# A change to a kernel

A Trainium2 kernel in raw Bass. Each change is traced through the code before it is run; then its result is given, and at the end why.

## The inputs

The reference program's inputs, by name, type and shape:

~~~text
L0_attn_x: float32 [8, 512, 128]
L0_attn_Wq: float32 [128, 128]
L0_attn_bq: float32 [128]
L0_attn_Wk: float32 [128, 128]
L0_attn_bk: float32 [128]
L0_attn_Wv: float32 [128, 128]
L0_attn_bv: float32 [128]
L0_attn_temperature: float32 [16, 1, 1]
L0_ffn_wqkv: float32 [2, 128, 1536]
L0_ffn_q_scale: float32 [2, 64]
L0_ffn_k_scale: float32 [2, 64]
L0_ffn_wo: float32 [2, 512, 128]
L0_ffn_ln_g: float32 [2, 128]
L0_ffn_ln_b: float32 [2, 128]
L0_ffn_w1: float32 [2, 128, 682]
L0_ffn_b1: float32 [2, 682]
L0_ffn_w2: float32 [2, 341, 128]
L0_ffn_b2: float32 [2, 128]
L0_c: float32 [8, 128]
L0_wmod: float32 [128, 768]
~~~

## The kernel

This version passes the check below. Parts that the changes do not touch are left out, as marked.

~~~python
from contextlib import ExitStack
import numpy as np
import concourse.bass as bass
from concourse import mybir
F32 = mybir.dt.float32
F32R = mybir.dt.float32r
BF16 = mybir.dt.bfloat16
ALU = mybir.AluOpType
ACT = mybir.ActivationFunctionType
AX = mybir.AxisListType
P = 128
B, T, D = 8, 512, 128
J = T // P
HA, DA = 16, 8
HQ = 4
L = 2
H, DH, W = 8, 64, 64
INNER = H * DH
PAIRS = H // 2
NW = T // W
HID = (D * 4 * 2) // 3
CH = [P, P, HID - 2 * P]
LN_EPS = 1e-5
NORM_MIN2 = 1e-24
SHIFT2 = 2.0 ** 20
MASKED = -3.0e38
A_BANKS = 4
A_UNITS = [(hh, j, q) for hh in range(HQ) for j in range(J) for q in range(HQ)]
A_ORDER = ["xT", "qT", "k", "v"] + A_UNITS
A_USE = {s: i for i, s in enumerate(A_ORDER)}
A_PER = len(A_ORDER) // A_BANKS
B_BANKS = 3
AT_UNITS = [(p, g) for p in range(PAIRS) for g in range(2)]
NU = len(AT_UNITS)
def b_order():
    out = [("x2T", 0), ("x2T", 1)]
    for l in range(L):
# ... lines 38 to 42 left out
        for n in range(len(AT_UNITS) + 2):
# ... lines 44 to 47 left out
            if n >= 2:
                out.append(("av", l, n - 2))
        out += [("wo", l), ("tok", l), ("lnT", l)]
        for c in range(3):
            out += [("gate", l, c), ("up", l, c)]
        out.append(("w2", l))
    return out + [("yT",)]
B_ORDER = b_order()
B_USE = {s: i for i, s in enumerate(B_ORDER)}
assert len(A_ORDER) % A_BANKS == 0 and len(B_ORDER) % B_BANKS == 0
B_PER = len(B_ORDER) // B_BANKS
GROUPS = [(hh, j) for hh in range(HQ) for j in range(J)]
E_RING = 3
N_W = 6
N_COLS = 2 + 3 * L + 6 * L + B
A_CHAIN = 2 + 3 + 2 + len(GROUPS)
B_CHAIN = (2 + 3) * (1 + L) + 3 * L
def build(nc, x, wmod, wqkv1, wqkv, wo, w1, w2, cols_in, rows_in_, rotary, out):
    with ExitStack() as ctx:
        def sb(name, shape, dt=F32):
            return ctx.enter_context(nc.sbuf_tensor(name, shape, dt))
        def sem(name):
            return ctx.enter_context(nc.semaphore(name))
# ... lines 71 to 89 left out
        ident = sb("ident", [P, P])
        ident_h = sb("ident_h", [P, P], BF16)
        mask = sb("mask", [P, 8 * 2 * W], BF16)
        x_sb = sb("x_sb", [P, 2, J, D])
        stats, mv = sb("stats", [P, J, 6]), sb("mv", [P, J, 2])
        var_e, logs, rstd0, tmp4 = (sb(n, [P, J]) for n in ("var_e", "logs", "rstd0", "tmp4"))
        qT = sb("qT", [D, J, P])
        hi, lo = sb("hi", [P, 2, J, D], F32R), sb("lo", [P, 2, J, D], F32R)
        k_rows = sb("k_rows", [P, HQ, HQ, T], F32R)
        v_rows = sb("v_rows", [P, HQ, T], F32R)
        neg_max = sb("neg_max", [P, len(A_UNITS)])
        z = sb("z", [P, len(A_UNITS)])
        rz = sb("rz", [P, len(A_UNITS)])
        E = sb("E", [P, E_RING, HQ, T])
        kf = E[:, 0, 0:2, :].rearrange("p n (j f) -> p n j f", j=J)
        hT = E[:, 0, 2, :].rearrange("p (j n) -> p j n", j=J)
        xn = E[:, 0, 3, :].rearrange("p (j f) -> p j f", j=J)
        qz = sb("qz", [P, HQ, J, HQ, 32])
        xn2 = sb("xn2", [P, J, D])
        stats2, mv2 = sb("stats2", [P, J, 6]), sb("mv2", [P, J, 2])
        var2, logs2, rstd02, tmp2 = (sb(n, [P, J]) for n in ("var2", "logs2", "rstd02", "tmp2"))
        y = sb("y", [D, T])
        hs = sb("hs", [D, T])
        sq = sb("sq", [P, 2, INNER])
        sinp = sb("sinp", [P, 2, INNER])
        work = sb("work", [P, 2 * J * INNER])
        qk = work[:, :].rearrange("p (i w n) -> p i w n", i=J, w=2)
        v_al = work[:, 0:J * INNER].rearrange("p (i n) -> p i n", i=J)
# ... lines 118 to 129 left out
        gated = hn
        wmod_sb = work[:, 0:6 * D]
        banks = [ctx.enter_context(nc.psum_tensor(f"bank{n}", [P, 512], F32)) for n in range(8)]
        O_BANK = banks[4]
        k_scr = nc.dram_tensor("k_scr", (HQ, HQ, 4, DA, T), F32)
        v_scr = nc.dram_tensor("v_scr", (HQ, HQ, 4, DA, T), F32)
# ... lines 136 to 140 left out
        x_loaded = sem("x_loaded")
# ... lines 142 to 157 left out
        b_var, b_log, b_rstd = sem("b_var"), sem("b_log"), sem("b_rstd")
# ... lines 159 to 171 left out
        out_ready = sem("out_ready")
        stored = sem("stored")
# ... lines 174 to 177 left out
        credited = a_free + b_free + [rows_in, av_done, parts_out, o_read, stored, ss_ready, rot_sum]
        def passed(eng, s, n):
            eng.wait_ge(s, n + 1)
        def a_take(pe, b, step):
# ... lines 182 to 191 left out
        def b_take(pe, b, step, *read):
            k, n = b_at(step)
            need = {k: n}
            for other in read:
                kk, m = b_at(other)
                need[kk] = max(need.get(kk, 0), m + 1)
            for kk, m in need.items():
                passed(pe, b_free[kk], b * B_PER + m)
            return banks[5 + k], b_full[k]
        def b_see(eng, b, step):
            k, n = b_at(step)
            eng.wait_ge(b_full[k], b * B_PER + n + 1)
            return banks[5 + k], b_free[k]
        def b_done(eng, b, *steps):
            need = {}
            for step in steps:
                k, n = b_at(step)
                need[k] = max(need.get(k, 0), n + 1)
            for k, n in need.items():
                passed(eng, b_free[k], b * B_PER + n)
        def stand(eng):
            eng.wait_ge(s_setup, 1)
        def y_done(eng, b, l, half):
# ... lines 215 to 222 left out
        def _(sp):
            def load(dst, src, s=s_w):
                sp.dma_start(dst, src).then_inc(s, 16)
            load(cols[:], cols_in, s_c)
            load(wmod_sb, wmod, s_c)
            load(wqkv1_sb[:], wqkv1)
            load(rows[:], rows_in_.partition_broadcast(P))
            load(wqkv_sb[:], wqkv)
            load(wo_sb[:], wo)
            load(w1_sb[:], w1)
            load(w2_sb[:], w2)
            for l in range(L):
                load(rot[:, l], rotary, s_rot)
            sp.wait_ge(s_mask_done, 1)
            load(mask[W:P], mask[0:W], s_mask_both)
            def a_load(b):
                stand(sp)
                passed(sp, stored, 16 * b)
                sp.dma_start(x_sb[:, b % 2], x[b].rearrange("(p j) f -> p j f", j=J)).then_inc(x_loaded, 16)
            def a_parts(b):
                passed(sp, rows_in, b * 16 * (HQ + 1))
                for n, (scr, parts) in enumerate(((k_scr, (hi, hi, lo, lo)), (v_scr, (hi, lo, hi, lo)))):
                    sp.wait_ge(parts_ready, b * 2 + n + 1)
                    for t, part in enumerate(parts):
                        sp.dma_start(scr[:, :, t].rearrange("q h d s -> (q h) d s"),
                                     part[:, n].rearrange("p j f -> p (j f)").bitcast(F32)).then_inc(parts_out, 16)
                passed(sp, parts_out, b * 16 * 8 + 16 * 8)
                passed(sp, av_done, b * len(GROUPS))
                for hh in range(HQ):
                    sp.dma_start(k_rows[32 * hh:32 * hh + 32, hh].bitcast(F32),
                                 k_scr[:, hh].rearrange("q t d s -> (t d) q s")).then_inc(rows_in, 16)
                sp.dma_start(v_rows[:].bitcast(F32), v_scr[:].rearrange("q h t d s -> (h t d) q s")).then_inc(rows_in, 16)
            def b_shift_v(b, l):
                b_done(sp, b, ("v", l, J - 1))
                sp.dma_start(v_sh[W:P, :, :], v_al[0:W, :, :]).then_inc(v_shifted, 16)
                sp.dma_start(v_sh[0:W, 1:J, :], v_al[W:P, 0:J - 1, :]).then_inc(v_shifted, 16)
            def b_store(b):
                sp.wait_ge(out_ready, b + 1)
                sp.dma_start(out[b].rearrange("(p j) f -> p j f", j=J), gated).then_inc(stored, 16)
            with sp.Fori(0, B) as b:
                a_load(b)
                a_parts(b)
                for l in range(L):
                    b_shift_v(b, l)
                b_store(b)
            passed(sp, stored, 16 * B)
        @block.gpsimd
        def _(pool):
            pool.memset(ident[:], 0.0).then_inc(s_zero, 1)
# ... lines 272 to 286 left out
            def b_rotary(b, l, n):
                i, w = divmod(n, 2)
                b_done(pool, b, ("qk"[w], l, i))
                pool.tensor_tensor(qk[:, i, w, :], qk[:, i, w, :], sinp[:, n % 2, :], ALU.add).then_inc(rot_sum, 1)
            def b_probs(b, l, u):
                pool.wait_ge(rz2_ready, (b * L + l) * NU + u + 1)
                pool.tensor_tensor(pr[:, u % 2], pr[:, u % 2],
                                   rz2[:, u, :].unsqueeze(2).broadcast_to([P, 4, 2 * W]),
# ... lines 295 to 302 left out
        def _(act):
            act.wait_ge(s_c, 32)
            act.activation(cT[:, 1, :], c_col, ACT.Exp, scale=-1.0).then_inc(s_silexp, 1)
            act.wait_ge(s_setup, 1)
            act.wait_ge(s_w, 16 * N_W)
            def a_prep(b):
                act.wait_ge(a_var, b + 1)
                act.activation(logs[:], var_e[:], ACT.Ln).then_inc(a_log, 1)
                act.wait_ge(a_log, b + 1)
                act.activation(rstd0[:], logs[:], ACT.Exp, scale=-0.5).then_inc(a_rstd, 1)
                stand(act)
                bank, free = a_see(act, b, "xT")
                act.activation(hT, bank[:].rearrange("p (j n) -> p j n", j=J), ACT.Identity,
                               scale=mod_col[:, b, 0:1], bias=mod_col[:, b, 1:2]).then_inc(free, 1)
                bank, free = a_see(act, b, "qT")
                act.activation(qT[:], bank[:].rearrange("p (j n) -> p j n", j=J), ACT.Identity,
                               bias=bq_col).then_inc(free, 1)
            def a_exp(b, n):
                g, q = divmod(n, HQ)
                bank, free = a_see(act, b, A_UNITS[n])
                act.wait_ge(max_ready, b * len(A_UNITS) + n + 1)
                if q == 0:
                    passed(act, av_done, b * len(GROUPS) + max(g - E_RING + 1, 0))
                act.activation(E[:, g % E_RING, q, :], bank[:], ACT.Exp, bias=neg_max[:, n:n + 1],
                               accum_out=z[:, n:n + 1]).then_inc(free, 1)
            def b_rsqrt(b, n):
                act.wait_ge(b_var, b * (1 + L) + n + 1)
                act.activation(logs2[:], var2[:], ACT.Ln).then_inc(b_log, 1)
                act.wait_ge(b_log, b * (1 + L) + n + 1)
                act.activation(rstd02[:], logs2[:], ACT.Exp, scale=-0.5).then_inc(b_rstd, 1)
            def b_enter(b):
                b_rsqrt(b, 0)
                y_rows = y[:].rearrange("f (p j) -> f j p", j=J)
                for n in range(2):
                    stand(act)
                    bank, free = b_see(act, b, ("x2T", n))
                    act.activation(y_rows[:, 2 * n:2 * n + 2], bank[:, 0:2 * P].rearrange("p (j n) -> p j n", j=2),
                                   ACT.Identity, scale=mod_col[:, b, 2:3],
                                   bias=mod_col[:, b, 3:4]).then_inc(free, 1)
            def b_shift(b, l, half):
                y_done(act, b, l, half)
                act.activation(hs[0:W, :], y[0:W, :], ACT.Copy).then_inc(hs_low, 1)
            def b_square(b, l, n):
                i, w = divmod(n, 2)
                bank, _ = b_see(act, b, ("qk"[w], l, i))
                passed(act, ss_ready, (b * L + l) * 2 * J + max(n - 1, 0))
                act.activation(sq[:, n % 2], bank[:], ACT.Square).then_inc(sq_ready, 1)
            def b_norm(b, l):
                act.wait_ge(ss_all, b * L + l + 1)
                act.activation(nlog[:], ss[:], ACT.Ln).then_inc(ss_log, 1)
                act.wait_ge(ss_log, b * L + l + 1)
                act.activation(rn[:], nlog[:], ACT.Exp, scale=-0.5).then_inc(ss_rsqrt, 1)
            def b_heads(b, l, i):
                bank, _ = b_see(act, b, ("qT", l, i))
                act.activation(q_bd[0:W, :, 2 * i:2 * i + 2, 0, :],
                               bank[:].rearrange("p (c w t) -> p c w t", c=PAIRS, w=2)[0:W],
                               ACT.Copy).then_inc(q_low, 1)
                bank, free = b_see(act, b, ("kT", l, i))
                act.activation(kT[:, :, W + P * i:W + P * i + P], bank[:].rearrange("p (c t) -> p c t", c=PAIRS),
                               ACT.Copy).then_inc(free, 1)
            def b_values(b, l, i):
                bank, free = b_see(act, b, ("v", l, i))
                act.activation(v_al[:, i, :], bank[:], ACT.Copy).then_inc(free, 1)
            def b_exp(b, l, u):
                bank, free = b_see(act, b, ("sim", l, u))
                act.wait_ge(max2, (b * L + l) * NU + u + 1)
                if u >= 2:
                    b_see(act, b, ("pT", l, u - 2))
# ... lines 371 to 374 left out
            def b_probsT(b, l, u):
                bank, free = b_see(act, b, ("pT", l, u))
                if u >= 2:
                    b_see(act, b, ("av", l, u - 2))
                act.activation(prT[:, u % 2], bank[:].rearrange("p (w n) -> p w n", w=4), ACT.Copy).then_inc(free, 1)
            def b_ln(b, l):
                b_rsqrt(b, 1 + l)
                bank, free = b_see(act, b, ("lnT", l))
                act.activation(h2T, bank[:], ACT.Identity, scale=lng_col[l], bias=lnb_col[l]).then_inc(free, 1)
            def b_gelu(b, l, k):
                bank, free = b_see(act, b, ("gate", l, k))
                if k == 2:
                    b_done(act, b, ("up", l, 0))
                act.activation(gel[k % 2][0:CH[k]], bank[0:CH[k]], ACT.Gelu,
                               bias=b1_col[l][1][k]).then_inc(free, 1)
            with act.Fori(0, B) as b:
                a_prep(b)
                for n in range(len(A_UNITS)):
                    a_exp(b, n)
                b_enter(b)
                for l in range(L):
                    b_shift(b, l, 0)
                    for n in range(2 * J):
                        b_square(b, l, n)
                    b_norm(b, l)
                    for i in range(J):
                        b_heads(b, l, i)
                    for i in range(J):
                        b_values(b, l, i)
                    for u in range(NU + 1):
                        if u < NU:
                            b_exp(b, l, u)
                        if u >= 1:
                            b_probsT(b, l, u - 1)
                    b_shift(b, l, 1)
                    b_ln(b, l)
                    for k in range(3):
                        b_gelu(b, l, k)
        @block.vector
        def _(dve):
            def chained(s, per):
                state = [0, 0]
# ... lines 417 to 466 left out
            dve.wait_ge(s_mask_both, 16)
            dve.tensor_scalar(bk_bc, bk_bc, temp_col, None, ALU.mult).then_inc(s_setup, 1)
            dve.wait_ge(s_setup, 1)
            def var_of(src, stats, mv, var, link, ready):
                for j in range(J):
                    last = dve.bn_stats(stats[:, j, :], src[:, j, :])
                link(last)
                dve.tensor_copy(var, ident[:, 0:J])
                for j in range(J):
                    last = dve.bn_aggr(mv[:, j, :], stats[:, j, :])
                link(last)
                dve.tensor_scalar(var, mv[:, :, 1], LN_EPS, None, ALU.add).then_inc(ready, 1)
            def newton(v, r, t, link):
                link(dve.scalar_tensor_tensor(t, v, -0.5, r, ALU.mult, ALU.mult))
                link(dve.tensor_tensor(t, t, r, ALU.mult))
                link(dve.scalar_tensor_tensor(r, t, 1.5, r, ALU.add, ALU.mult))
            def normalize(dst, src, mv, rstd):
                for j in range(J):
                    last = dve.tensor_scalar(dst[:, j, :], src[:, j, :], mv[:, j, 0:1], rstd[:, j:j + 1],
                                             ALU.subtract, ALU.mult)
                return last
            def a_ln(b):
                a_start(b)
                stand(dve)
                dve.wait_ge(x_loaded, 16 * b + 16)
                xb = x_sb[:, b % 2]
                var_of(xb, stats, mv, var_e[:], a_link, a_var)
                dve.wait_ge(a_rstd, b + 1)
                newton(var_e[:], rstd0[:], tmp4[:], a_link)
                normalize(xn, xb, mv, rstd0).then_inc(xn_ready, 1)
            def a_split(b):
                for n, step in enumerate("kv"):
                    bank, free = a_see(dve, b, step)
                    src = bank[:].rearrange("p (j f) -> p j f", j=J)
                    if n == 0:
                        passed(dve, parts_out, b * 16 * 8)
                        dve.scalar_tensor_tensor(kf[:, n], src, temp_col,
                                                 bk_bc.unsqueeze(1).broadcast_to([P, J, D]),
                                                 ALU.mult, ALU.add).then_inc(free, 1)
                    else:
                        dve.tensor_tensor(kf[:, n], src, bv_bc.unsqueeze(1).broadcast_to([P, J, D]),
                                          ALU.add).then_inc(free, 1)
                    a_done(dve, b, step)
                    a_link(dve.tensor_copy(hi[:, n], kf[:, n]))
                    dve.tensor_tensor(lo[:, n], kf[:, n], hi[:, n].bitcast(F32), ALU.subtract).then_inc(parts_ready, 1)
            def a_max(b, n):
                bank, _ = a_see(dve, b, A_UNITS[n])
                dve.tensor_reduce(neg_max[:, n:n + 1], bank[:], AX.X, ALU.max, negate=True).then_inc(max_ready, 1)
            def a_weigh(b, g):
                hh, j = GROUPS[g]
                a_done(dve, b, A_UNITS[HQ * g + HQ - 1])
                a_link(dve.reciprocal(rz[:, HQ * g:HQ * g + HQ], z[:, HQ * g:HQ * g + HQ]))
                if g == 0:
                    a_done(dve, b, "qT")
                dve.tensor_tensor(qz[:, hh, j, :, DA * hh:DA * hh + DA],
                                  qT[:, j, :].rearrange("p (q h d) -> p q h d", q=HQ, h=HQ)[:, :, hh, :],
                                  rz[:, HQ * g:HQ * g + HQ].unsqueeze(2).broadcast_to([P, HQ, DA]),
                                  ALU.mult).then_inc(qz_ready, 1)
            def a_residual(b):
                passed(dve, av_done, b * len(GROUPS) + len(GROUPS))
                dve.tensor_tensor(xn, O_BANK[:].rearrange("p (j f) -> p j f", j=J),
                                  gate_bc[:, 0, b, :].unsqueeze(1).broadcast_to([P, J, D]),
                                  ALU.mult).then_inc(o_read, 1)
                passed(dve, o_read, b + 1)
                xb = x_sb[:, b % 2]
                dve.tensor_tensor(xb, xb, xn, ALU.add).then_inc(x2_ready, 1)
                a_end()
            def b_enter(b):
                b_start(b)
                stand(dve)
                dve.wait_ge(x2_ready, b + 1)
                xb = x_sb[:, b % 2]
                var_of(xb, stats2, mv2, var2[:], b_link, b_var)
                dve.wait_ge(b_rstd, b * (1 + L) + 1)
                newton(var2[:], rstd02[:], tmp2[:], b_link)
                normalize(xn2, xb, mv2, rstd02).then_inc(xn2_ready, 1)
            def b_shift(b, l, half):
                y_done(dve, b, l, half)
                dve.tensor_copy(hs[W:P, 1:T], y[W:P, 0:T - 1]).then_inc(hs_up, 1)
            def b_rotate(b, l, n):
                i, w = divmod(n, 2)
                k = (b * L + l) * 2 * J + n
                dve.wait_ge(sq_ready, k + 1)
                bank, free = b_see(dve, b, ("qk"[w], l, i))
                dve.tensor_tensor(qk[:, i, w, :].rearrange("p (h d) -> p h d", h=H),
                                  bank[:].rearrange("p (h d) -> p h d", h=H),
                                  rot[:, l, i, w, 0, :].unsqueeze(1).broadcast_to([P, H, DH]), ALU.mult)
                passed(dve, rot_sum, (b * L + l) * 2 * J + max(n - 1, 0))
                dve.tensor_tensor(sinp[:, n % 2, :].rearrange("p (h a r) -> p h a r", h=H, a=2),
                                  bank[:].rearrange("p (h a r) -> p h a r", h=H, a=2)[:, :, ::-1, :],
                                  rot[:, l, i, w, 1, :].rearrange("p (a r) -> p a r", a=2).unsqueeze(1)
                                  .broadcast_to([P, H, 2, 32]), ALU.mult).then_inc(free, 1)
                dve.tensor_reduce(ss[:, i, w, :], sq[:, n % 2, :].rearrange("p (h d) -> p h d", h=H),
                                  AX.X, ALU.add).then_inc(ss_ready, 1)
            def b_norm(b, l):
                passed(dve, ss_ready, (b * L + l + 1) * 2 * J)
                dve.tensor_scalar(ss[:], ss[:], NORM_MIN2, SHIFT2, ALU.max, ALU.mult).then_inc(ss_all, 1)
                dve.wait_ge(ss_rsqrt, b * L + l + 1)
                newton(ss[:], rn[:], nt[:], b_link)
                for i in range(J):
                    passed(dve, rot_sum, (b * L + l) * 2 * J + 2 * i + 2)
                    v = qk[:, i].rearrange("p w (h d) -> p (w h) d", h=H)
                    dve.tensor_tensor(v, v, rn[:, i].rearrange("p w h -> p (w h)").unsqueeze(2)
                                      .broadcast_to([P, 2 * H, DH]), ALU.mult).then_inc(qk_ready, 1)
            def b_heads(b, l, i):
                bank, free = b_see(dve, b, ("qT", l, i))
                dve.wait_ge(q_low, (b * L + l) * J + i + 1)
                dve.tensor_copy(q_bd[W:P, :, 2 * i:2 * i + 2, 1, :],
                                bank[:].rearrange("p (c w t) -> p c w t", c=PAIRS, w=2)[W:P]).then_inc(free, 1)
            def b_pad_v(b, l):
                b_see(dve, b, ("v", l, 0))
                dve.memset(v_sh[0:W, 0, :], 0.0).then_inc(v_pad, 1)
            def b_max(b, l, u):
                bank, _ = b_see(dve, b, ("sim", l, u))
                dve.tensor_reduce(neg2[:, u, :], bank[:].rearrange("p (w n) -> p w n", w=4), AX.X, ALU.max,
                                  negate=True).then_inc(max2, 1)
            def b_sums(b, l, u):
                b_done(dve, b, ("sim", l, u))
                dve.reciprocal(rz2[:, u, :], z2[:, u, :]).then_inc(rz2_ready, 1)
            def b_heads_out(b, l, u):
# ... lines 587 to 590 left out
                dve.tensor_copy(dst[0:W], src[0:W, :, 0, :])
                dve.tensor_copy(dst[W:P], src[W:P, :, 1, :]).then_inc(free, 1)
            def b_residual(b, l):
                bank, free = b_see(dve, b, ("wo", l))
                y_read(dve, b, l, 0)
                dve.tensor_tensor(y[:], bank[:], y[:], ALU.add).then_inc(free, 1)
            def y_read(dve, b, l, half):
                dve.wait_ge(hs_low, (b * L + l) * 2 + half + 1)
                dve.wait_ge(hs_up, (b * L + l) * 2 + half + 1)
            def b_ln(b, l):
                stand(dve)
                bank, free = b_see(dve, b, ("tok", l))
                src = bank[:].rearrange("p (j f) -> p j f", j=J)
                var_of(src, stats2, mv2, var2[:], b_link, b_var)
                dve.wait_ge(b_rstd, b * (1 + L) + 2 + l)
                newton(var2[:], rstd02[:], tmp2[:], b_link)
                normalize(hn, src, mv2, rstd02).then_inc(free, 1)
            def b_up(b, l, k):
                bank, free = b_see(dve, b, ("up", l, k))
                b_done(dve, b, ("gate", l, k))
                dve.scalar_tensor_tensor(up[k][0:CH[k]], bank[0:CH[k]], b1_col[l][0][k],
                                         gel[k % 2][0:CH[k]], ALU.add, ALU.mult).then_inc(free, 1)
            def b_down(b, l):
                bank, free = b_see(dve, b, ("w2", l))
                y_read(dve, b, l, 1)
                dve.scalar_tensor_tensor(y[:], bank[:], b2_col[l], y[:], ALU.add, ALU.add).then_inc(free, 1)
            def b_out(b):
                bank, free = b_see(dve, b, ("yT",))
                passed(dve, stored, 16 * b)
                dve.tensor_tensor(gated, bank[:].rearrange("p (j f) -> p j f", j=J),
                                  gate_bc[:, 1, b, :].unsqueeze(1).broadcast_to([P, J, D]),
                                  ALU.mult).then_inc(free, 1)
                b_done(dve, b, ("yT",))
                dve.tensor_tensor(gated, gated, x_sb[:, b % 2], ALU.add).then_inc(out_ready, 1)
                b_end()
            with dve.Fori(0, B) as b:
                a_ln(b)
                a_split(b)
                for n in range(len(A_UNITS) + 2):
                    if n < len(A_UNITS):
                        a_max(b, n)
                    if n >= 5 and (n - 5) % HQ == 0:
                        a_weigh(b, (n - 5) // HQ)
                a_residual(b)
                b_enter(b)
                for l in range(L):
                    b_shift(b, l, 0)
                    for n in range(2 * J):
                        b_rotate(b, l, n)
                    b_norm(b, l)
                    for i in range(J):
                        b_heads(b, l, i)
                    b_pad_v(b, l)
                    for u in range(NU + 2):
                        if u < NU:
                            b_max(b, l, u)
                        if 1 <= u <= NU:
                            b_sums(b, l, u - 1)
                        if u >= 2:
                            b_heads_out(b, l, u - 2)
                    b_residual(b, l)
                    b_shift(b, l, 1)
                    b_ln(b, l)
                    for k in range(3):
                        b_up(b, l, k)
                    b_down(b, l)
                b_out(b)
        @block.tensor
        def _(pe):
            pe.wait_ge(s_c, 32)
            pe.wait_ge(s_sil, 1)
# ... lines 662 to 672 left out
            pe.wait_ge(s_ident, 2)
            def a_transpose(b):
                pe.wait_ge(xn_ready, b + 1)
                bank, full = a_take(pe, b, "xT")
                for j in range(J):
                    last = pe.transpose(bank[:, P * j:P * (j + 1)], xn[:, j, :], ident[:])
                last.then_inc(full, 1)
            def a_project(b):
                a_done(pe, b, "xT")
                bank, full = a_take(pe, b, "qT")
                pe.matmul(bank[:], wq_sb, E[:, 0, 2, :], start=True, stop=True).then_inc(full, 1)
                for step, w in (("k", wk_sb), ("v", wv_sb)):
                    bank, full = a_take(pe, b, step)
                    for j in range(J):
                        last = pe.matmul(bank[:, D * j:D * (j + 1)], hT[:, j, :], w, start=True, stop=True)
                    last.then_inc(full, 1)
            def a_scores(b, n):
                hh, j, q = A_UNITS[n]
                if n == 0:
                    passed(pe, rows_in, (b + 1) * 16 * (HQ + 1))
                bank, full = a_take(pe, b, A_UNITS[n])
                pe.matmul(bank[:], k_rows[:, hh, q, P * j:P * (j + 1)], v_rows[:, q, :],
                          start=True, stop=True).then_inc(full, 1)
            def a_values(b, g):
                hh, j = GROUPS[g]
                pe.wait_ge(qz_ready, b * len(GROUPS) + g + 1)
                if g == 0:
                    passed(pe, o_read, b)
                for q in range(HQ):
                    last = pe.matmul(O_BANK[32 * q:32 * q + 32, :], qz[:, hh, j, q, :], E[:, g % E_RING, q, :],
                                     start=(g == 0), stop=(g == len(GROUPS) - 1))
                last.then_inc(av_done, 1)
            def b_enter(b):
                pe.wait_ge(xn2_ready, b + 1)
                for n in range(2):
                    bank, full = b_take(pe, b, ("x2T", n))
                    for j in range(2):
                        last = pe.transpose(bank[:, P * j:P * (j + 1)], xn2[:, 2 * n + j, :], ident[:])
                    last.then_inc(full, 1)
            def hs_wait(b, l, half):
                pe.wait_ge(hs_low, (b * L + l) * 2 + half + 1)
                pe.wait_ge(hs_up, (b * L + l) * 2 + half + 1)
            def b_project(b, l, i, w):
                bank, full = b_take(pe, b, ("qkv"[w], l, i))
                pe.matmul(bank[:], hs[:, P * i:P * (i + 1)], wqkv_sb[:, l, INNER * w:INNER * (w + 1)],
                          start=True, stop=True).then_inc(full, 1)
            def b_heads(b, l, i):
                pe.wait_ge(qk_ready, (b * L + l) * J + i + 1)
                for w in range(2):
                    bank, full = b_take(pe, b, (("qT", "kT")[w], l, i))
                    for p in range(PAIRS):
                        last = pe.transpose(bank[:, P * p:P * (p + 1)], qk[:, i, w, P * p:P * (p + 1)], ident[:])
                    last.then_inc(full, 1)
# ... lines 726 to 736 left out
            def b_probsT(b, l, u):
                pe.wait_ge(pr_ready, (b * L + l) * NU + u + 1)
                bank, full = b_take(pe, b, ("pT", l, u))
                for w in range(4):
                    last = pe.transpose(bank[:, P * w:P * (w + 1)], pr[:, u % 2, w, :], ident[:])
                last.then_inc(full, 1)
            def b_values(b, l, u):
                p, g = AT_UNITS[u]
                if u == 0:
                    pe.wait_ge(v_shifted, (b * L + l + 1) * 32)
                    pe.wait_ge(v_pad, b * L + l + 1)
                tiles = [("v", l, i) for i in range(J)] if u == 0 else []
                bank, full = b_take(pe, b, ("av", l, u), ("pT", l, u), *tiles)
                for w in range(4):
                    n = 4 * g + w
                    v = v_al[:, n // 2] if n % 2 else v_sh[:, n // 2]
                    last = pe.matmul(bank[:, P * w:P * (w + 1)], v[:, P * p:P * (p + 1)], prT[:, u % 2, w, :],
                                     start=True, stop=True)
                last.then_inc(full, 1)
            def b_project_out(b, l):
                bank, full = b_take(pe, b, ("wo", l), *(("av", l, u) for u in range(NU)))
                for p in range(PAIRS):
                    last = pe.matmul(bank[:], wo_sb[:, l, p, :], oT[:, p, :], start=(p == 0), stop=(p == PAIRS - 1))
                last.then_inc(full, 1)
            def b_ln(b, l):
                hs_wait(b, l, 1)
                bank, full = b_take(pe, b, ("tok", l))
                for i in range(J):
                    last = pe.transpose(bank[:, P * i:P * (i + 1)], hs[:, P * i:P * (i + 1)], ident[:])
                last.then_inc(full, 1)
                bank, full = b_take(pe, b, ("lnT", l), ("tok", l))
                for i in range(J):
                    last = pe.transpose(bank[:, P * i:P * (i + 1)], hn[:, i, :], ident[:])
                last.then_inc(full, 1)
            def b_hidden(b, l, k, a):
                bank, full = b_take(pe, b, (("up", "gate")[a], l, k), ("lnT", l))
                o = a * HID + P * k
                pe.matmul(bank[0:CH[k]], w1_sb[:, l, o:o + CH[k]], h2T, start=True, stop=True).then_inc(full, 1)
            def b_down(b, l):
                bank, full = b_take(pe, b, ("w2", l), *(("up", l, k) for k in range(3)))
                for k in range(3):
                    last = pe.matmul(bank[:], w2_sb[0:CH[k], l, k, :], up[k][0:CH[k]], start=(k == 0), stop=(k == 2))
                last.then_inc(full, 1)
# ... lines 780 to 782 left out
                for j in range(J):
                    last = pe.transpose(bank[:, P * j:P * (j + 1)], y_rows[:, j, :], ident[:])
                last.then_inc(full, 1)
            with pe.Fori(0, B) as b:
                a_transpose(b)
                a_project(b)
                for n in range(len(A_UNITS)):
                    a_scores(b, n)
                    if n >= 7 and (n - 7) % HQ == 0:
                        a_values(b, (n - 7) // HQ)
                a_values(b, len(GROUPS) - 1)
                b_enter(b)
                for l in range(L):
                    hs_wait(b, l, 0)
                    for i in range(J):
                        for w in range(2):
                            b_project(b, l, i, w)
                    for i in range(J):
                        b_heads(b, l, i)
                    for i in range(J):
                        b_project(b, l, i, 2)
                    for u in range(NU + 2):
                        if u < NU:
                            b_scores(b, l, u)
                        if 1 <= u <= NU:
                            b_probsT(b, l, u - 1)
                        if u >= 2:
                            b_values(b, l, u - 2)
                    b_project_out(b, l)
                    b_ln(b, l)
                    for k in range(3):
                        b_hidden(b, l, k, 1)
                        b_hidden(b, l, k, 0)
                    b_down(b, l)
                b_leave(b)
def laid_out(inputs):
    a = {n[3:]: np.asarray(v) for n, v in inputs.items()}
    cols = np.zeros((P, N_COLS), np.float32)
    cols[:, 0] = a["attn_bq"]
# ... lines 822 to 859 left out
def kernel(**inputs):
# ... lines 861 to 864 left out
    for name, a in laid_out(inputs).items():
        a = np.ascontiguousarray(a)
        arrays[f"in_{name}"] = a
        args.append(nc.dram_tensor(f"in_{name}", a.shape, mybir.dt.from_np(a.dtype), kind="ExternalInput").ap())
    out = nc.dram_tensor("out", (B, T, D), F32, kind="ExternalOutput").ap()
# ... lines 870 to 873 left out
~~~

## The check

Each version is built for the chip and then run in the instruction-level simulator with its race detector on. The run must end, and the outputs must be finite and agree with the reference within bounds. A version can fail by a data race, a semaphore race, a deadlock, NaN or inf, wrong values, a read of memory that it has not written, or a refusal by the build. The simulator fills memory that was never written with NaN and refuses most reads of bytes that still belong to an earlier tile.

## Change 1, to the kernel above

~~~diff
--- before.py
+++ after.py
@@ -24,6 +24,7 @@
 NORM_MIN2 = 1e-24
 SHIFT2 = 2.0 ** 20
 MASKED = -3.0e38
+EXP_LN = "natural_log_exp_and_others"
 A_BANKS = 4
 A_UNITS = [(hh, j, q) for hh in range(HQ) for j in range(J) for q in range(HQ)]
 A_ORDER = ["xT", "qT", "k", "v"] + A_UNITS
@@ -52,12 +53,32 @@
             out += [("gate", l, c), ("up", l, c)]
         out.append(("w2", l))
     return out + [("yT",)]
+UNITS_AFTER = {}
+for _l in range(L):
+    UNITS_AFTER.update({("rotate", _l, n): _l * (n % 2) for n in range(2 * J)})
+    UNITS_AFTER["norm", _l] = 4 * _l
+    UNITS_AFTER.update({("heads", _l, i): _l for i in range(J)})
+    UNITS_AFTER.update({("v", _l, i): 1 for i in range(J)})
+    UNITS_AFTER.update({("att", _l, n): 2 for n in range(NU)})
+    UNITS_AFTER["wo", _l] = 4
+    UNITS_AFTER["ln", _l] = 0 if _l else 2
+    UNITS_AFTER["down", _l] = 0 if _l else 2
+LEAD = 2
+LAG = 3
+def units_after(*place):
+    names = list(UNITS_AFTER)
+    if place not in UNITS_AFTER:
+        return range(0)
+    first = sum(UNITS_AFTER[n] for n in names[:names.index(place)])
+    return range(first, first + UNITS_AFTER[place])
+assert sum(UNITS_AFTER.values()) == len(A_UNITS)
 B_ORDER = b_order()
 B_USE = {s: i for i, s in enumerate(B_ORDER)}
 assert len(A_ORDER) % A_BANKS == 0 and len(B_ORDER) % B_BANKS == 0
 B_PER = len(B_ORDER) // B_BANKS
 GROUPS = [(hh, j) for hh in range(HQ) for j in range(J)]
 E_RING = 3
+X_SLOTS = 3
 N_W = 6
 N_COLS = 2 + 3 * L + 6 * L + B
 A_CHAIN = 2 + 3 + 2 + len(GROUPS)
@@ -90,7 +111,7 @@
         ident = sb("ident", [P, P])
         ident_h = sb("ident_h", [P, P], BF16)
         mask = sb("mask", [P, 8 * 2 * W], BF16)
-        x_sb = sb("x_sb", [P, 2, J, D])
+        x_sb = sb("x_sb", [P, X_SLOTS, J, D])
         stats, mv = sb("stats", [P, J, 6]), sb("mv", [P, J, 2])
         var_e, logs, rstd0, tmp4 = (sb(n, [P, J]) for n in ("var_e", "logs", "rstd0", "tmp4"))
         qT = sb("qT", [D, J, P])
@@ -105,12 +126,12 @@
         hT = E[:, 0, 2, :].rearrange("p (j n) -> p j n", j=J)
         xn = E[:, 0, 3, :].rearrange("p (j f) -> p j f", j=J)
         qz = sb("qz", [P, HQ, J, HQ, 32])
-        xn2 = sb("xn2", [P, J, D])
         stats2, mv2 = sb("stats2", [P, J, 6]), sb("mv2", [P, J, 2])
         var2, logs2, rstd02, tmp2 = (sb(n, [P, J]) for n in ("var2", "logs2", "rstd02", "tmp2"))
         y = sb("y", [D, T])
         hs = sb("hs", [D, T])
         sq = sb("sq", [P, 2, INNER])
+        xn2 = sq[:, 0].rearrange("p (j f) -> p j f", j=J)
         sinp = sb("sinp", [P, 2, INNER])
         work = sb("work", [P, 2 * J * INNER])
         qk = work[:, :].rearrange("p (i w n) -> p i w n", i=J, w=2)
@@ -236,9 +257,7 @@
             sp.wait_ge(s_mask_done, 1)
             load(mask[W:P], mask[0:W], s_mask_both)
             def a_load(b):
-                stand(sp)
-                passed(sp, stored, 16 * b)
-                sp.dma_start(x_sb[:, b % 2], x[b].rearrange("(p j) f -> p j f", j=J)).then_inc(x_loaded, 16)
+                sp.dma_start(x_sb[:, b % X_SLOTS], x[b].rearrange("(p j) f -> p j f", j=J)).then_inc(x_loaded, 16)
             def a_parts(b):
                 passed(sp, rows_in, b * 16 * (HQ + 1))
                 for n, (scr, parts) in enumerate(((k_scr, (hi, hi, lo, lo)), (v_scr, (hi, lo, hi, lo)))):
@@ -259,12 +278,27 @@
             def b_store(b):
                 sp.wait_ge(out_ready, b + 1)
                 sp.dma_start(out[b].rearrange("(p j) f -> p j f", j=J), gated).then_inc(stored, 16)
-            with sp.Fori(0, B) as b:
-                a_load(b)
-                a_parts(b)
+            def batch(b, loads=True):
+                if loads:
+                    ahead = b + 2
+                    stand(sp)
+                    passed(sp, stored, 16 * b)
+                    sp.wait_ge(x_loaded, 16 * b + 32)
+                    a_load(ahead)
+                a_parts(b + 1)
                 for l in range(L):
                     b_shift_v(b, l)
                 b_store(b)
+            a_load(0)
+            sp.wait_ge(x_loaded, 16)
+            a_load(1)
+            a_parts(0)
+            with sp.Fori(0, B - 2) as b:
+                batch(b)
+            batch(B - 2, False)
+            for l in range(L):
+                b_shift_v(B - 1, l)
+            b_store(B - 1)
             passed(sp, stored, 16 * B)
         @block.gpsimd
         def _(pool):
@@ -305,11 +339,12 @@
             act.activation(cT[:, 1, :], c_col, ACT.Exp, scale=-1.0).then_inc(s_silexp, 1)
             act.wait_ge(s_setup, 1)
             act.wait_ge(s_w, 16 * N_W)
-            def a_prep(b):
+            def a_rsqrt(b):
                 act.wait_ge(a_var, b + 1)
                 act.activation(logs[:], var_e[:], ACT.Ln).then_inc(a_log, 1)
                 act.wait_ge(a_log, b + 1)
                 act.activation(rstd0[:], logs[:], ACT.Exp, scale=-0.5).then_inc(a_rstd, 1)
+            def a_prep(b):
                 stand(act)
                 bank, free = a_see(act, b, "xT")
                 act.activation(hT, bank[:].rearrange("p (j n) -> p j n", j=J), ACT.Identity,
@@ -331,7 +366,6 @@
                 act.wait_ge(b_log, b * (1 + L) + n + 1)
                 act.activation(rstd02[:], logs2[:], ACT.Exp, scale=-0.5).then_inc(b_rstd, 1)
             def b_enter(b):
-                b_rsqrt(b, 0)
                 y_rows = y[:].rearrange("f (p j) -> f j p", j=J)
                 for n in range(2):
                     stand(act)
@@ -378,7 +412,6 @@
                     b_see(act, b, ("av", l, u - 2))
                 act.activation(prT[:, u % 2], bank[:].rearrange("p (w n) -> p w n", w=4), ACT.Copy).then_inc(free, 1)
             def b_ln(b, l):
-                b_rsqrt(b, 1 + l)
                 bank, free = b_see(act, b, ("lnT", l))
                 act.activation(h2T, bank[:], ACT.Identity, scale=lng_col[l], bias=lnb_col[l]).then_inc(free, 1)
             def b_gelu(b, l, k):
@@ -387,29 +420,54 @@
                     b_done(act, b, ("up", l, 0))
                 act.activation(gel[k % 2][0:CH[k]], bank[0:CH[k]], ACT.Gelu,
                                bias=b1_col[l][1][k]).then_inc(free, 1)
-            with act.Fori(0, B) as b:
-                a_prep(b)
-                for n in range(len(A_UNITS)):
+            def a_units(b, *place):
+                for n in units_after(*place) if b is not None else ():
                     a_exp(b, n)
+            def batch(b, nxt=None):
+                act.preload_act_table_set(EXP_LN)
+                b_rsqrt(b, 0)
+                if nxt is not None:
+                    a_rsqrt(nxt)
                 b_enter(b)
                 for l in range(L):
                     b_shift(b, l, 0)
+                    if l == 0 and nxt is not None:
+                        a_prep(nxt)
                     for n in range(2 * J):
                         b_square(b, l, n)
+                        a_units(nxt, "rotate", l, n)
+                    a_units(nxt, "norm", l)
                     b_norm(b, l)
                     for i in range(J):
                         b_heads(b, l, i)
+                        a_units(nxt, "heads", l, i)
                     for i in range(J):
                         b_values(b, l, i)
+                        a_units(nxt, "v", l, i)
                     for u in range(NU + 1):
                         if u < NU:
                             b_exp(b, l, u)
                         if u >= 1:
                             b_probsT(b, l, u - 1)
+                        a_units(nxt, "att", l, u)
+                    a_units(nxt, "wo", l)
                     b_shift(b, l, 1)
+                    b_rsqrt(b, 1 + l)
+                    a_units(nxt, "ln", l)
                     b_ln(b, l)
                     for k in range(3):
                         b_gelu(b, l, k)
+                    if l < L - 1:
+                        act.preload_act_table_set(EXP_LN)
+                    a_units(nxt, "down", l)
+            act.preload_act_table_set(EXP_LN)
+            a_rsqrt(0)
+            a_prep(0)
+            for n in range(len(A_UNITS)):
+                a_exp(0, n)
+            with act.Fori(0, B - 1) as b:
+                batch(b, b + 1)
+            batch(B - 1)
         @block.vector
         def _(dve):
             def chained(s, per):
@@ -485,12 +543,14 @@
                     last = dve.tensor_scalar(dst[:, j, :], src[:, j, :], mv[:, j, 0:1], rstd[:, j:j + 1],
                                              ALU.subtract, ALU.mult)
                 return last
-            def a_ln(b):
+            def a_var_of(b):
                 a_start(b)
                 stand(dve)
                 dve.wait_ge(x_loaded, 16 * b + 16)
-                xb = x_sb[:, b % 2]
+                xb = x_sb[:, b % X_SLOTS]
                 var_of(xb, stats, mv, var_e[:], a_link, a_var)
+            def a_normalize(b):
+                xb = x_sb[:, b % X_SLOTS]
                 dve.wait_ge(a_rstd, b + 1)
                 newton(var_e[:], rstd0[:], tmp4[:], a_link)
                 normalize(xn, xb, mv, rstd0).then_inc(xn_ready, 1)
@@ -528,15 +588,17 @@
                                   gate_bc[:, 0, b, :].unsqueeze(1).broadcast_to([P, J, D]),
                                   ALU.mult).then_inc(o_read, 1)
                 passed(dve, o_read, b + 1)
-                xb = x_sb[:, b % 2]
+                xb = x_sb[:, b % X_SLOTS]
                 dve.tensor_tensor(xb, xb, xn, ALU.add).then_inc(x2_ready, 1)
                 a_end()
             def b_enter(b):
                 b_start(b)
                 stand(dve)
                 dve.wait_ge(x2_ready, b + 1)
-                xb = x_sb[:, b % 2]
+                xb = x_sb[:, b % X_SLOTS]
                 var_of(xb, stats2, mv2, var2[:], b_link, b_var)
+            def b_enter_normalize(b):
+                xb = x_sb[:, b % X_SLOTS]
                 dve.wait_ge(b_rstd, b * (1 + L) + 1)
                 newton(var2[:], rstd02[:], tmp2[:], b_link)
                 normalize(xn2, xb, mv2, rstd02).then_inc(xn2_ready, 1)
@@ -546,6 +608,8 @@
             def b_rotate(b, l, n):
                 i, w = divmod(n, 2)
                 k = (b * L + l) * 2 * J + n
+                if l == 0 and n == 0:
+                    passed(dve, stored, 16 * b)
                 dve.wait_ge(sq_ready, k + 1)
                 bank, free = b_see(dve, b, ("qk"[w], l, i))
                 dve.tensor_tensor(qk[:, i, w, :].rearrange("p (h d) -> p h d", h=H),
@@ -597,11 +661,13 @@
             def y_read(dve, b, l, half):
                 dve.wait_ge(hs_low, (b * L + l) * 2 + half + 1)
                 dve.wait_ge(hs_up, (b * L + l) * 2 + half + 1)
+            def b_ln_var(b, l):
+                stand(dve)
+                bank, _ = b_see(dve, b, ("tok", l))
+                var_of(bank[:].rearrange("p (j f) -> p j f", j=J), stats2, mv2, var2[:], b_link, b_var)
             def b_ln(b, l):
-                stand(dve)
                 bank, free = b_see(dve, b, ("tok", l))
                 src = bank[:].rearrange("p (j f) -> p j f", j=J)
-                var_of(src, stats2, mv2, var2[:], b_link, b_var)
                 dve.wait_ge(b_rstd, b * (1 + L) + 2 + l)
                 newton(var2[:], rstd02[:], tmp2[:], b_link)
                 normalize(hn, src, mv2, rstd02).then_inc(free, 1)
@@ -616,31 +682,46 @@
                 dve.scalar_tensor_tensor(y[:], bank[:], b2_col[l], y[:], ALU.add, ALU.add).then_inc(free, 1)
             def b_out(b):
                 bank, free = b_see(dve, b, ("yT",))
-                passed(dve, stored, 16 * b)
                 dve.tensor_tensor(gated, bank[:].rearrange("p (j f) -> p j f", j=J),
                                   gate_bc[:, 1, b, :].unsqueeze(1).broadcast_to([P, J, D]),
                                   ALU.mult).then_inc(free, 1)
                 b_done(dve, b, ("yT",))
-                dve.tensor_tensor(gated, gated, x_sb[:, b % 2], ALU.add).then_inc(out_ready, 1)
+                dve.tensor_tensor(gated, gated, x_sb[:, b % X_SLOTS], ALU.add).then_inc(out_ready, 1)
                 b_end()
-            with dve.Fori(0, B) as b:
-                a_ln(b)
-                a_split(b)
-                for n in range(len(A_UNITS) + 2):
-                    if n < len(A_UNITS):
-                        a_max(b, n)
-                    if n >= 5 and (n - 5) % HQ == 0:
-                        a_weigh(b, (n - 5) // HQ)
+            def a_unit(b, n):
+                if n < len(A_UNITS):
+                    a_max(b, n)
+                if n >= HQ - 1 + LAG - 1 and (n - (HQ - 1 + LAG - 1)) % HQ == 0:
+                    a_weigh(b, (n - (HQ - 1 + LAG - 1)) // HQ)
+            def a_units(b, *place):
+                for n in units_after(*place) if b is not None else ():
+                    a_unit(b, n)
+            def a_finish(b):
+                for n in range(len(A_UNITS), len(A_UNITS) + LAG):
+                    a_unit(b, n)
                 a_residual(b)
+            def batch(b, nxt=None):
                 b_enter(b)
+                if nxt is not None:
+                    a_var_of(nxt)
+                b_enter_normalize(b)
+                if nxt is not None:
+                    a_normalize(nxt)
                 for l in range(L):
                     b_shift(b, l, 0)
+                    if l == 0 and nxt is not None:
+                        a_split(nxt)
                     for n in range(2 * J):
                         b_rotate(b, l, n)
+                        a_units(nxt, "rotate", l, n)
+                    a_units(nxt, "norm", l)
                     b_norm(b, l)
                     for i in range(J):
                         b_heads(b, l, i)
+                        a_units(nxt, "heads", l, i)
                     b_pad_v(b, l)
+                    for i in range(J):
+                        a_units(nxt, "v", l, i)
                     for u in range(NU + 2):
                         if u < NU:
                             b_max(b, l, u)
@@ -648,13 +729,29 @@
                             b_sums(b, l, u - 1)
                         if u >= 2:
                             b_heads_out(b, l, u - 2)
+                        a_units(nxt, "att", l, u)
+                    a_units(nxt, "wo", l)
                     b_residual(b, l)
                     b_shift(b, l, 1)
+                    b_ln_var(b, l)
+                    a_units(nxt, "ln", l)
                     b_ln(b, l)
                     for k in range(3):
                         b_up(b, l, k)
+                    a_units(nxt, "down", l)
+                    if l == L - 1 and nxt is not None:
+                        a_finish(nxt)
                     b_down(b, l)
                 b_out(b)
+            a_var_of(0)
+            a_normalize(0)
+            a_split(0)
+            for n in range(len(A_UNITS)):
+                a_unit(0, n)
+            a_finish(0)
+            with dve.Fori(0, B - 1) as b:
+                batch(b, b + 1)
+            batch(B - 1)
         @block.tensor
         def _(pe):
             pe.wait_ge(s_c, 32)
@@ -758,12 +855,13 @@
                 for p in range(PAIRS):
                     last = pe.matmul(bank[:], wo_sb[:, l, p, :], oT[:, p, :], start=(p == 0), stop=(p == PAIRS - 1))
                 last.then_inc(full, 1)
-            def b_ln(b, l):
+            def b_ln_in(b, l):
                 hs_wait(b, l, 1)
                 bank, full = b_take(pe, b, ("tok", l))
                 for i in range(J):
                     last = pe.transpose(bank[:, P * i:P * (i + 1)], hs[:, P * i:P * (i + 1)], ident[:])
                 last.then_inc(full, 1)
+            def b_ln_out(b, l):
                 bank, full = b_take(pe, b, ("lnT", l), ("tok", l))
                 for i in range(J):
                     last = pe.transpose(bank[:, P * i:P * (i + 1)], hn[:, i, :], ident[:])
@@ -783,24 +881,41 @@
                 for j in range(J):
                     last = pe.transpose(bank[:, P * j:P * (j + 1)], y_rows[:, j, :], ident[:])
                 last.then_inc(full, 1)
-            with pe.Fori(0, B) as b:
-                a_transpose(b)
-                a_project(b)
-                for n in range(len(A_UNITS)):
+            def a_unit(b, n):
+                if n + LEAD < len(A_UNITS):
+                    a_scores(b, n + LEAD)
+                if n >= HQ - 1 + LAG and (n - (HQ - 1 + LAG)) % HQ == 0:
+                    a_values(b, (n - (HQ - 1 + LAG)) // HQ)
+            def a_units(b, *place):
+                for n in units_after(*place) if b is not None else ():
+                    if n == 0:
+                        a_begin(b)
+                    a_unit(b, n)
+            def a_begin(b):
+                for n in range(LEAD):
                     a_scores(b, n)
-                    if n >= 7 and (n - 7) % HQ == 0:
-                        a_values(b, (n - 7) // HQ)
-                a_values(b, len(GROUPS) - 1)
+            def a_finish(b):
+                for n in range(len(A_UNITS), len(A_UNITS) + LAG):
+                    a_unit(b, n)
+            def batch(b, nxt=None):
                 b_enter(b)
+                if nxt is not None:
+                    a_transpose(nxt)
                 for l in range(L):
+                    if l == 0 and nxt is not None:
+                        a_project(nxt)
                     hs_wait(b, l, 0)
                     for i in range(J):
                         for w in range(2):
                             b_project(b, l, i, w)
+                            a_units(nxt, "rotate", l, 2 * i + w)
+                    a_units(nxt, "norm", l)
                     for i in range(J):
                         b_heads(b, l, i)
+                        a_units(nxt, "heads", l, i)
                     for i in range(J):
                         b_project(b, l, i, 2)
+                        a_units(nxt, "v", l, i)
                     for u in range(NU + 2):
                         if u < NU:
                             b_scores(b, l, u)
@@ -808,13 +923,29 @@
                             b_probsT(b, l, u - 1)
                         if u >= 2:
                             b_values(b, l, u - 2)
+                        a_units(nxt, "att", l, u)
                     b_project_out(b, l)
-                    b_ln(b, l)
+                    a_units(nxt, "wo", l)
+                    b_ln_in(b, l)
+                    a_units(nxt, "ln", l)
+                    b_ln_out(b, l)
                     for k in range(3):
                         b_hidden(b, l, k, 1)
                         b_hidden(b, l, k, 0)
+                    a_units(nxt, "down", l)
+                    if l == L - 1 and nxt is not None:
+                        a_finish(nxt)
                     b_down(b, l)
                 b_leave(b)
+            a_transpose(0)
+            a_project(0)
+            a_begin(0)
+            for n in range(len(A_UNITS)):
+                a_unit(0, n)
+            a_finish(0)
+            with pe.Fori(0, B - 1) as b:
+                batch(b, b + 1)
+            batch(B - 1)
 def laid_out(inputs):
     a = {n[3:]: np.asarray(v) for n, v in inputs.items()}
     cols = np.zeros((P, N_COLS), np.float32)
~~~

### Trace

1. The diff in order.
   - Constants: `EXP_LN`, the `UNITS_AFTER` table, `LEAD=2`, `LAG=3`, `X_SLOTS=3`.
   - Buffers: `x_sb` goes from 2 to 3 slots, and `xn2` becomes a view of `sq[:, 0]`.
   - SP: `a_load` loses `stand` and the `stored` wait, both moved into `batch`. Loads run two ahead and `a_parts` one ahead, with a prologue and tail.
   - ACT: `a_prep` and `b_rsqrt` calls are separated out, three table preloads appear, and A units of `nxt` are spread through batch b.
   - DVE: `a_ln`, `b_enter` and `b_ln` are split. The `stored` wait moves from `b_out` to the first `b_rotate`. Units are interleaved.
   - PE: `b_ln` is split, scores lead by two, units are interleaved.

2. Table counts. For l=0, v gives 4, att 8×2=16, wo 4, ln 2, down 2: 28 units, 0..27. For l=1, rotate gives 4 (odd n), norm 4, heads 4, v 4, att 16, wo 4: 36 units, 28..63. The sum is 64, as the assert demands. `("att", l, 8)` and `9` are absent and give `range(0)`. Every engine visits the places in table order.

3. Group coverage. DVE weighs g at n=4g+5, so g=15 falls at 65. PE multiplies g at n=4g+6, so g=15 falls at 66. `a_finish` covers 64, 65, 66, so all 16 groups run. A links are 2+3+2+16=23=`A_CHAIN`; B links are 5·3+3·2=21=`B_CHAIN`. The body of `chained` is left out, but A and B have separate names and `a_start`/`a_end` still pair once per batch.

4. Space. `x_sb` gains 4·128·4=2048 bytes per partition, and the removed `xn2` gave back 2048. The total does not change.

5. Can a load overwrite a live x slot? At b, SP waits `stored` ≥ 16b+1 and `x_loaded` ≥ 16b+32, then loads b+2 into slot (b+2)%3=(b-1)%3. Batch b-1's last read of that slot is the final add in `b_out(b-1)`, which increments `out_ready`, which precedes its store. At b=0 slot 2 is fresh; at b=5 slot 1 held batch 4, stored five times (81 with credit). Loads are serialized through `x_loaded`, so the DVE's wait for 16b+16 cannot be met by a later load's partial increments. That matters because the Trainium skill warns that DMAs sharing a semaphore in flight can fill each other's counts.

6. SP trip coverage. The prologue loads 0 and 1 and does parts 0. The loop, b=0..5, loads 2..7, does parts 1..6 and stores 0..5. The tail does parts 7 and stores 6 and 7. The prologue loads skip `stand`; they touch only `x_sb`, whose printed users are all after the DVE's `stand`. Setup lines are partly left out.

7. Is the in-flight store of `gated` overwritten now? `gated` is `hn`; its placement is left out, so take it as lying in `work`. The first printed writer of `work` in batch b is `b_rotate(b,0,0)`, now preceded by `passed(dve, stored, 16 * b)`: the stores of 0..b-1. `v_al` on ACT comes after PE's `b_heads`, which waits `qk_ready`; Pool's add follows rotate through the bank release. ACT's square writes `sq`, not `work`. Removing the wait in `b_out` is covered by this earlier one on the same engine.

8. `xn2` on `sq[:,0]`. The old sum-of-squares reads end with `ss_ready`, which DVE awaits in `b_norm`. DVE then writes `xn2`, and PE transposes it into both x2T banks. ACT waits for both banks in `b_enter` before `b_square(b,0,0)` writes `sq[:,0]`. DVE also saw every previous `sq_ready`. Both new directions are ordered.

9. E slot 0 aliases. `xn`, `kf` and `hT` of `nxt` are written during batch b. The earlier A ended in `a_residual`, which waited all 16 `av_done` and then incremented `x2_ready`, awaited in DVE `b_enter`. So `a_normalize(nxt)` follows the last read of old `xn`. `hT` on ACT follows the xT bank, hence `xn_ready`. `a_exp(nxt,0)` overwrites `kf` only after scores, hence `rows_in`, hence both `parts_ready`.

10. `y` across batches. ACT `b_enter(b+1)` overwrites `y` while PE `b_leave(b)` read it. DVE's `b_out(b)` saw yT full before producing `xn2_ready(b+1)`, which PE awaits before x2T, which ACT awaits. Ordered without the old x-load chain.

11. Entry cycle? DVE: var b, var nxt, normalize b, normalize nxt. ACT: rsqrt b, rsqrt nxt, then x2T. PE: x2T, then xT of nxt. Next, ACT does `b_shift` and then `a_prep(nxt)`; PE does `a_project(nxt)` and then `hs_wait`; DVE does `b_shift` and then `a_split`. `hs_low` and `hs_up` come before the A work on their engines, so nothing waits backward. The body of `y_done` is left out.

12. Unit cycle? PE unit n writes score n+2, whose bank was used by n-2, so it needs `a_exp(n-2)`.
    - n=0: `a_begin` waits `rows_in`; SP's `a_parts(nxt)` needs `a_split`, already issued, and it precedes `b_shift_v(b,0)` on SP.
    - Middle, wo n=22: score 24 needs exp 20, in ACT's wo place, which needs max 20 in DVE's wo place, whose score was issued at PE n=18. Values(4) needs weigh(4) at DVE n=21, needing exp 19 from att. No B step stands between the units within the wo place.
    - Ln 24, 25: weigh(5) needs exp 23, before ACT's `b_shift`. ACT does rsqrt before these units, and DVE's variance precedes them too.
    - Rotate in l=1, n=30 after project 5: weigh(6) is at DVE n=29, after rotate 3.
    - End: PE's `a_finish` precedes `b_down`, as DVE's does, so `a_residual` gets its `av_done`.

13. E ring: exp of unit 4g needs values(g-3), at PE n=4g-6, always an earlier unit. In att, PE's units at u precede iteration u+1's `b_scores`, and DVE and ACT need only scores already issued.

14. `b_ln_var` reads tok without releasing it; `normalize` in `b_ln` releases it, and PE's lnT names ("tok", l) as awaited. `lnT` cannot read `hn` early. O_BANK: `a_values(nxt,0)` waits `o_read` ≥ nxt+1, the previous residual.

15. Build questions. `(b + 2) % X_SLOTS` is a register modulo by three where two was used; the Trainium skill does not say whether that lowers. The set name does exist there, holding both exp and ln; the preload call changes no data.

16. No printed line fails. The riskiest new access is rotate's write into `work` against the store of `gated`, closed by `passed(dve, stored, 16 * b)` in `b_rotate`. Residual doubt lies in modulo three and the left-out chains. The forecast is a pass.

Verdict before the run: it passes the check (chance of passing: 73 in 100).

### Result

The version passed the check.

## Why change 1 passed

A near version failed with a semaphore race:

~~~text
SemaphoreRace: DVE (I-1876) waits for semaphore $113 x_loaded >= 16, which can be met by SP (I-64) (incremented it to 16) and also by SP (I-65) (incremented it to 32): on hardware the wait may pass after either.
~~~

From that version to this one:

~~~diff
--- before.py
+++ after.py
@@ -281,7 +281,9 @@
             def batch(b, loads=True):
                 if loads:
+                    ahead = b + 2
                     stand(sp)
                     passed(sp, stored, 16 * b)
-                    a_load(b + 2)
+                    sp.wait_ge(x_loaded, 16 * b + 32)
+                    a_load(ahead)
                 a_parts(b + 1)
                 for l in range(L):
@@ -289,4 +291,5 @@
                 b_store(b)
             a_load(0)
+            sp.wait_ge(x_loaded, 16)
             a_load(1)
             a_parts(0)
~~~

The change loads x two batches ahead, so two loads could be in flight on one semaphore, `x_loaded`. The version before could not do that: `a_load(b)` waited for the stores of all earlier batches, and each store came after the DVE had waited for its own load.

The near version issued `a_load(0)` and `a_load(1)` with nothing between them. Its message says that the DVE's wait for `x_loaded` >= 16 can be met by SP I-64, which took the semaphore to 16, and by SP I-65, which took it to 32. Those are likely the two prologue loads, and the wait is `dve.wait_ge(x_loaded, 16 * b + 16)` at b=0.

The deciding rule stands in the message: different increments must not be able to meet one wait. The Trainium skill's DMA page gives the chip's side: two DMAs in flight on one semaphore can fill each other's counts before the earlier has landed.

Here `sp.wait_ge(x_loaded, 16)` separates loads 0 and 1. In the loop `sp.wait_ge(x_loaded, 16 * b + 32)` comes before `a_load(ahead)`: loads 0 to b+1 are b+2 loads, hence 16b+32. At b=5 that is 112 before load 7. The loop wait removed alone was not run.

The trace in hindsight. The forecast was right. Step 5 decided it: "Loads are serialized through `x_loaded`" is the property the near version lacked, though the step quotes only the loop's wait and not the prologue's. Step 16 ranked the store of `gated` as the riskiest access instead; the near version's run speaks only to the loads. Steps 3, 7 and 11 leaned on left-out lines: `chained`, the placement of `hn` and `y_done`. Step 12 used the left-out `a_take`. The result settles step 15's doubt about modulo three for the build and the simulator; it settles nothing about the chip.

To carry over. When a change lets DMA loads that share one semaphore run ahead, and a wait asks for less than the total of those in flight, check that each load is issued only after a wait for the full count of all earlier ones, in the prologue as well as in the loop.
